# Moving work across phase boundaries on the scalar, vector and tensor queues: the first part's copy-out, the second part's first one-hot step, and the tail of the last sweep

A Trainium2 kernel in raw Bass, reviewed for correctness before it was run.

## The reference

~~~python
import numpy as np
import jax
import jax.numpy as jnp
def _softmax(x, axis=-1):
    return jax.nn.softmax(x, axis=axis)
def _gelu(x):
    return jax.nn.gelu(x, approximate=True)
def _silu(x):
    return jax.nn.silu(x)
def _sigmoid(x):
    return jax.nn.sigmoid(x)
def _layernorm(x, axis=-1, eps=1e-05):
    m = jnp.mean(x, axis=axis, keepdims=True)
    v = jnp.var(x, axis=axis, keepdims=True)
    return (x - m) / jnp.sqrt(v + eps)
def _scatter_add(tgt, idx, src, axis=0):
    return tgt.at[idx].add(src)
def _segment_sum(src, seg, n):
    return jax.ops.segment_sum(src, seg, n)
kernel_name = 'mk_gnn_ffn_d1_gnn_r32_d017de'
def setup_inputs(seed: int=0):
    np.random.seed(seed)
    _w = jnp.asarray
    def _rec_inputs():
        import jax
        import jax.numpy as jnp
        _gk = jax.random.key(seed)
        x = -0.000125 + 0.9999 * jax.random.normal(jax.random.fold_in(_gk, 1), (2048, 512), jnp.float32)
        src = jax.random.randint(jax.random.fold_in(_gk, 2), (32768,), 0, 2048, jnp.int32)
        dst = jnp.minimum((2048 * jax.random.uniform(jax.random.fold_in(_gk, 3), (32768,)) ** 2.0).astype(jnp.int32), 65535)
        _o = jnp.argsort(dst, stable=True)
        src = src[_o]
        dst = dst[_o]
        edge_weight = jax.random.uniform(jax.random.fold_in(_gk, 12), (32768,), jnp.float32, 0.0, 0.999998)
        return (x, src, dst, edge_weight)
    x, src, dst, edge_weight = _rec_inputs()
    def _L0_gnn_setup():
        import jax, jax.numpy as jnp
        import numpy as np
        N_NODES = 2048
        N_EDGES = 16384
        FEAT_DIM = 512
        EMBED_DIM = 512
        key = jax.random.key(seed)
        k1, k2, k3, k4, k5 = jax.random.split(key, 5)
        x = jax.random.normal(k1, (N_NODES, FEAT_DIM), dtype=jnp.float32)
        limit = float(np.sqrt(6.0 / (EMBED_DIM + FEAT_DIM)))
        weight = jax.random.uniform(k2, (EMBED_DIM, FEAT_DIM), dtype=jnp.float32, minval=-limit, maxval=limit)
        row = jax.random.randint(k3, (N_EDGES,), 0, N_NODES, dtype=jnp.int64)
        col = jax.random.randint(k4, (N_EDGES,), 0, N_NODES, dtype=jnp.int64)
        vals = jax.random.uniform(k5, (N_EDGES,), dtype=jnp.float32)
        return {'x': x, 'weight': weight, 'row': row, 'col': col, 'vals': vals}
    _L0_gnn_all = _L0_gnn_setup()
    _L0_gnn_in = {k: v for k, v in _L0_gnn_all.items() if k in ('weight',)}
    del _L0_gnn_all
    def _L0_ffn_setup():
        import jax, jax.numpy as jnp
        import numpy as np
        D_MODEL, D_FF, N_EXPERTS, TOP_K = (512, 64, 8, 2)
        key = jax.random.key(seed)
        ks = jax.random.split(key, 7)
        B, S = (2, 64)
        x = jax.random.normal(ks[0], (B, S, D_MODEL), dtype=jnp.float32)
        s1 = 1.0 / np.sqrt(D_MODEL)
        s2 = 1.0 / np.sqrt(D_FF)
        Wg = jax.random.normal(ks[1], (D_MODEL, N_EXPERTS), dtype=jnp.float32) * s1
        bg = jnp.zeros((N_EXPERTS,), dtype=jnp.float32)
        W1 = jax.random.normal(ks[2], (N_EXPERTS, D_MODEL, D_FF), dtype=jnp.float32) * s1
        b1 = jax.random.normal(ks[3], (N_EXPERTS, D_FF), dtype=jnp.float32) * s1
        W2 = jax.random.normal(ks[4], (N_EXPERTS, D_FF, D_MODEL), dtype=jnp.float32) * s2
        b2 = jax.random.normal(ks[5], (N_EXPERTS, D_MODEL), dtype=jnp.float32) * s2
        return {'x': x, 'Wg': Wg, 'bg': bg, 'W1': W1, 'b1': b1, 'W2': W2, 'b2': b2}
    _L0_ffn_all = _L0_ffn_setup()
    _L0_ffn_in = {k: v for k, v in _L0_ffn_all.items() if k in ('Wg', 'bg', 'W1', 'b1', 'W2', 'b2')}
    del _L0_ffn_all
    return {'x': x, 'src': src, 'dst': dst, 'edge_weight': edge_weight, 'L0_gnn_weight': _L0_gnn_in['weight'], 'L0_ffn_Wg': _L0_ffn_in['Wg'], 'L0_ffn_bg': _L0_ffn_in['bg'], 'L0_ffn_W1': _L0_ffn_in['W1'], 'L0_ffn_b1': _L0_ffn_in['b1'], 'L0_ffn_W2': _L0_ffn_in['W2'], 'L0_ffn_b2': _L0_ffn_in['b2']}
def reference(x, src, dst, edge_weight, L0_gnn_weight, L0_ffn_Wg, L0_ffn_bg, L0_ffn_W1, L0_ffn_b1, L0_ffn_W2, L0_ffn_b2):
    import jax
    import jax.numpy as jnp
    def _L0_gnn_ref(x, weight, row, col, vals):
        import jax, jax.numpy as jnp
        import numpy as np
        N_NODES = 2048
        N_EDGES = 16384
        FEAT_DIM = 512
        EMBED_DIM = 512
        h = jnp.einsum('nf,ef->ne', x, weight)
        msgs = vals[:, None] * h[col]
        out = jax.ops.segment_sum(msgs, row, num_segments=N_NODES)
        return out
    def _L0_ffn_ref(x, Wg, bg, W1, b1, W2, b2):
        import jax, jax.numpy as jnp
        import numpy as np
        D_MODEL, D_FF, N_EXPERTS, TOP_K = (512, 64, 8, 2)
        B, S, D = x.shape
        xt = x.reshape(B * S, D)
        gate_logits = xt @ Wg + bg
        gate_scores = jax.nn.softmax(gate_logits, axis=-1)
        topk_scores, topk_idx = jax.lax.top_k(gate_scores, TOP_K)
        topk_scores = topk_scores / jnp.sum(topk_scores, axis=-1, keepdims=True)
        combine = jnp.sum(jax.nn.one_hot(topk_idx, N_EXPERTS, dtype=xt.dtype) * topk_scores[..., None], axis=1)
        h = jax.nn.gelu(jnp.einsum('td,edf->etf', xt, W1) + b1[:, None, :], approximate=False)
        expert_out = jnp.einsum('etf,efd->etd', h, W2) + b2[:, None, :]
        out = jnp.einsum('te,etd->td', combine, expert_out)
        return out.reshape(B, S, D)
    x = x + _L0_gnn_ref(_layernorm(x, axis=-1), L0_gnn_weight, src, dst, edge_weight)
    x = x + _L0_ffn_ref(_layernorm(x, axis=-1)[None], L0_ffn_Wg, L0_ffn_bg, L0_ffn_W1, L0_ffn_b1, L0_ffn_W2, L0_ffn_b2)[0]
    return x
_drawn_inputs = setup_inputs
def setup_inputs(seed=0):
    import zlib
    import numpy as np
    out = dict(_drawn_inputs(seed))
    spreads = {'L0_ffn_bg': (0.0, 0.1)}
    factors = {'L0_ffn_b1': 8.0}
    for name, (base, spread) in spreads.items():
        noise = np.random.default_rng([zlib.crc32(name.encode()), seed]).standard_normal(out[name].shape)
        drawn = base * np.exp(spread * noise) if base else spread * noise
        out[name] = jnp.asarray(drawn.astype(out[name].dtype))
    for name, factor in factors.items():
        out[name] = (out[name] * factor).astype(out[name].dtype)
    return out
~~~

## The kernel before

This version passed the check below.

Parts that the change does not touch are left out, as marked.

~~~python
import concourse.bass as bass
from concourse import mybir
from contextlib import ExitStack
F32 = mybir.dt.float32
F16 = mybir.dt.float16
I32 = mybir.dt.int32
U32 = mybir.dt.uint32
ALU = mybir.AluOpType
ACT = mybir.ActivationFunctionType
AX = mybir.AxisListType
P = 128
N, D, E = 2048, 512, 32768
NE, FF = 8, 64
NB = N // P
KD = D // P
KF = NE * FF // P
T = E // P
RB = 4
PARTS = 2
CT = (T * 3 // 8, T * 5 // 8)
C0 = (0, CT[0])
GT = (7, 11)
GTM = max(GT)
CAP = tuple(g * P for g in GT)
Q = tuple(NB * g for g in GT)
Q0 = (0, Q[0])
QM = max(Q)
STEP = 8
STEPS = tuple(c // STEP for c in CT)
S0 = (0, STEPS[0])
TI = 4
SUB = tuple(tuple(min(TI, g - t) for t in range(0, g, TI)) for g in GT)
SUBS = tuple(len(n) for n in SUB)
SLOTS = 2 * GTM
SLOT0 = ((GTM - GT[0], GTM), (0, GTM))
OUTER = GTM - GT[0]
INNER = 2 * GT[0]
FOLDED = 2
assert FOLDED * TI == 2 * KD and all(n == TI for n in SUB[1][:FOLDED])
assert OUTER * 2 * D == 4 * STEP * P and 3 * NB * T + RB * T <= INNER * 2 * D
STACK = 96
SC_W = 4096.0
SC_X = 256.0
SC_M = 256.0
SC_H = 256.0
SC_C = 256.0
EPS = 1e-5
MAGIC = float(0x5F3759DF)
# ... lines 49 to 71 left out
def gnn_moe(nc, x, src, dst, w, wg, gate_w, gate_b, w1, b1, w2, b2, out, h_dram, cap=CAP):
    ctx = ExitStack()
    with ctx:
        def sb(name, shape, dt):
            return ctx.enter_context(nc.sbuf_tensor(name, shape, dt))
        def sem(name):
            return ctx.enter_context(nc.semaphore(name))
# ... lines 79 to 163 left out
        bank = [ctx.enter_context(nc.psum_tensor(f"bank{i}", [P, D], F32)) for i in range(8)]
        H_BANK, X_BANK = (0, 1), (6, 7)
        SUM_BANK = (0, 1)
        SORT_BANK = (2, 3, 4, 5)
# ... lines 168 to 199 left out
        block = ctx.enter_context(nc.Block())
        def wait(eng, semaphore, value):
            if not isinstance(value, int) or value > 0:
                eng.wait_ge(semaphore, value)
        def wait_alone(eng, semaphore, value):
# ... lines 205 to 207 left out
            eng.wait_ge(semaphore, value)
        def sweep(eng, body, start, loops, stop, order=None, per=0):
            n = start
            for a, b in (*loops, (stop, stop)):
# ... lines 212 to 222 left out
        NODES = (0, ((2, STEPS[0] - 2),), NB)
        DOUBLE = (STEPS[1] - NB + 2)
        FIRST = (0, ((2, DOUBLE), (DOUBLE, NB - 4)), NB)
        SECOND = (0, ((6, NB - 2),), NB + 3)
        def h_at(t, at):
            if at < INNER:
                return rows[:, bass.ds(t + OUTER, 1), :].rearrange("p o d -> p (o d)")
            return result[:, t - INNER, :].bitcast(F16)
        @block.sync
        def _(sp):
            sp.dma_start(src_i[:, :], src.rearrange("(p c) -> p c", p=P)).then_inc(s_src, 16)
            xv = x.rearrange("(b p) d -> p b d", p=P)
            for q in range(4):
                sp.dma_start(acc[:, 4 * q:4 * q + 4, :], xv[:, 4 * q:4 * q + 4, :]).then_inc(s_x[q], 16)
                if q == 0:
                    sp.dma_start(wg_in[:, :, :], wg.rearrange("(k p) f -> p k f", p=P)).then_inc(s_wg, 16)
# ... lines 239 to 247 left out
            sp.dma_start(b1_col[:, :], b1.rearrange("e f -> (e f)").rearrange("(k p) -> p k", p=P),
                         allow_slow_non_contiguous=True).then_inc(s_small, 16)
            sp.wait_ge(consts_made, 1)
            for row in range(0, STACK, 32):
                sp.dma_start(b2_in[row:row + NE, :], b2).then_inc(s_small, 16)
            def store_h(t, h, at):
                sp.wait_ge(h_split, t + 1)
                sp.dma_start(h_dram[bass.ds(t * P, P), :], h_at(t, at)).then_inc(h_stored, 16)
            sweep(sp, store_h, 0, ((0, INNER),), NB)
            def store(b, h, at):
                sp.wait_ge(result_made, b + 1)
                sp.dma_start(out[bass.ds(b * P, P), :], result[:, h, :]).then_inc(stored[h], 16)
            sweep(sp, store, 0, ((0, NB),), NB)
            for h in range(2):
                sp.wait_ge(stored[h], 16 * NB // 2)
            sp.wait_ge(h_stored, 16 * NB)
        @block.gpsimd
        def _(g):
# ... lines 266 to 278 left out
            own(nc.gpsimd.memset(at16[:, :, :, :], 0.0))
            nc.gpsimd.memset(share16[:, :, :, :], 0.0).then_inc(consts_made, 1)
            own(nc.gpsimd.iota(iota[:, :], pattern=[[1, P]], base=0, channel_multiplier=0,
                               allow_small_or_imprecise_dtypes=True))
# ... lines 283 to 321 left out
            with g.If(spill > 0):
                with g.Fori(0, T) as t:
                    g.wait_ge(sp_read, t * NB + 1)
                    nc.gpsimd.tensor_copy(spill_at[:, :], dst_i[:, bass.ds(t, 1)]).then_inc(sp_idx, 1)
                    wait_alone(g, sp_idx, t + 1)
                    g.indirect_dma_start(spill_rows[:, :], None, h_dram[:, :],
                                         bass.IndirectOffsetOnAxis(ap=spill_at[:, 0:1], axis=0)).then_inc(sp_got, 16)
            sweep(g, gather, NB, ((NB, 2 * NB),), 2 * NB)
        @block.scalar
        def _(a):
            own = Order(a, act, wait_alone)
            for q in range(3):
# ... lines 334 to 338 left out
                four = slice(4 * q, 4 * q + 4)
                own(nc.scalar.activation(neg_mean[:, four], sums[:, four], ACT.Copy, scale=-1.0 / D))
                for b in tiles:
                    own(nc.scalar.activation(xn[:, b % 2, :], acc[:, b, :], ACT.Square, bias=neg_mean[:, b:b + 1],
                                             accum_out=squares[:, b:b + 1]))
            nc.scalar.activation(sums[:, 0:1], neg_mean[:, 0:1], ACT.Copy).then_inc(squares_made, 1)
            for k in range(KD):
                a.wait_ge(wgT_moved, k + 1)
                nc.scalar.activation(wgT[:, 0, k, :], bank[4 + k][:, :], ACT.Copy, scale=SC_M).then_inc(wgT_hi, 1)
            a.wait_ge(unfit_summed, 1)
            nc.scalar.activation(spill_i[:, :], bank[1][:, 0:1], ACT.Copy).then_inc(spill_known, 1)
            a.wait_ge(rstd_made, 1)
            def rows_of(t, h):
                wait(a, xnT_moved, t - 1)
                nc.scalar.activation(xn[:, h, :], acc[:, bass.ds(t, 1), :].rearrange("p o d -> p (o d)"),
                                     ACT.Identity, bias=shift[:, bass.ds(t, 1)], scale=rstd[:, bass.ds(t, 1)])\
                  .then_inc(xn_made, 1)
            def transposed_hi(t, h):
                a.wait_ge(xnT_moved, t + 1)
                wait(a, h_summed, t - 1)
                nc.scalar.activation(xnT[:, h, 0, :, :].rearrange("p k n -> p (k n)"), bank[X_BANK[h]][:, :],
                                     ACT.Copy, scale=SC_X).then_inc(xnT_hi, 1)
            def places_low(c, s, h):
                a.wait_ge(plain_made, s + (S0[c] + 1))
                for j in range(STEP):
                    last = nc.scalar.activation(rows_oh[h][:, 3, j // TI, :, j % TI], plain_oh[:, h, j // TI, :, j % TI],
                                                ACT.Copy, scale=w_low[:, bass.ds(s * STEP + (C0[c] + j), 1)])
                last.then_inc(low_made, 1)
            def node(t, h, at):
                if at < NB - 1:
                    transposed_hi(t + 1, 1 - h)
                if at < NB - 2:
                    rows_of(t + 2, h)
                if at < STEPS[0] - 1:
                    places_low(0, t + 1, 1 - h)
                a.wait_ge(h_summed, t + 1)
                nc.scalar.activation(h_at(t, at)[:, 0:D], bank[H_BANK[h]][:, :],
                                     ACT.Copy, scale=SC_H / (SC_X * SC_M)).then_inc(h_hi, 1)
            rows_of(0, 0)
            rows_of(1, 1)
            transposed_hi(0, 0)
            places_low(0, 0, 0)
            sweep(a, node, *NODES)
            def copy_part(c):
                a.wait_ge(part_sorted, c + 1)
                for f in range(4):
                    nc.scalar.activation(sorted_f[:, f, Q0[c]:Q0[c] + Q[c]], bank[SORT_BANK[f]][:, 0:Q[c]], ACT.Copy)\
                      .then_inc(part_copied, 1)
                a.wait_ge(part_copied, 4 * (c + 1))
            def stage(n, h, at):
                c = at // NB
                first = bass.ds(n * GT[c] + (Q0[c] - c * NB * GT[c]), GT[c])
                wait(a, sums_done, n - 1)
                nc.scalar.activation(at16[:, h, :, 0:GT[c]], sorted_f[:, 1:4, first], ACT.Copy)
                nc.scalar.activation(at_i[:, h, 0:GT[c]], sorted_f[:, 0, first], ACT.Copy).then_inc(staged, 1)
            def times_ratio(n, h, sub):
                pe_tiles = (n - (h + NB)) * (8 * TI) + (16 * TI + 8 * NB * SUB[0][sub])
                a.wait_ge(gathered[h][sub], pe_tiles)
                wait(a, folded, (n - NB) * FOLDED + (sub - 1))
                for t in range(TI):
                    last = nc.scalar.activation(ratio_rows[:, sub, t, :], rows[:, SLOT0[1][h] + sub * TI + t, 0:D],
                                                ACT.Copy, scale=ratio[:, bass.ds((n - NB) * GT[1] + (sub * TI + t), 1)])
                last.then_inc(ratio_rows_made, 1)
            copy_part(0)
            stage(0, 0, 0)
            stage(1, 1, 1)
            def first_sweep(n, h, at):
                if at < DOUBLE:
                    places_low(1, n * 2 + 2, 0)
                    places_low(1, n * 2 + 3, 1)
                elif at < NB - 4:
                    places_low(1, n + (DOUBLE + 2), h)
                elif at == NB - 2:
                    copy_part(1)
                stage(n + 2, h, at + 2)
            places_low(1, 0, 0)
            places_low(1, 1, 1)
            sweep(a, first_sweep, *FIRST)
            a.wait_ge(s_small, 96)
            a.wait_ge(ratio_made, 1)
            for sub in range(FOLDED):
                times_ratio(NB, 0, sub)
            def second_sweep(p, h, at):
                b, d, bh = p - 1, p - 2, 1 - h
                row = acc[:, bass.ds(p, 1), :].rearrange("p o d -> p (o d)") if at < NB else None
                if 2 <= at < NB + 2:
                    a.wait_ge(shareT_moved, d + 1)
                    nc.scalar.activation(shareT[:, h, :], bank[SHARE_T][0:STACK, 0:P // 2].bitcast(F16), ACT.Copy)\
                      .then_inc(shareT_made, 1)
                if at < NB - 1:
                    times_ratio(p + (NB + 1), bh, 0)
                if 1 <= at < NB + 1:
                    a.wait_ge(yT_moved, b + 1)
                    nc.scalar.activation(xnT[:, bh, 0, :, :].rearrange("p k n -> p (k n)"), bank[XT2][:, :],
                                         ACT.Copy, scale=SC_X).then_inc(yT_hi, 1)
                if 2 <= at < NB + 2:
                    a.wait_ge(shared_made, d + 1)
                    nc.scalar.activation(sharedT[:, h, 0, :, :].rearrange("p k n -> p (k n)"), shared[:, h, :],
                                         ACT.Copy).then_inc(shared_hi, 1)
                if at < NB - 2:
                    stage(p + (NB + 2), h, NB)
                if at < NB:
                    wait_alone(a, mean_known, p + 1)
                    nc.scalar.activation(xn[:, h, :], row, ACT.Square, bias=neg_mean[:, h:h + 1],
                                         accum_out=squares[:, h:h + 1]).then_inc(squares2_made, 1)
                if 1 <= at < NB + 1:
                    a.wait_ge(top_known, b + 1)
                    nc.scalar.activation(tanh_half[:, bh, :], lead[:, bh, :], ACT.Tanh, scale=0.5).then_inc(tanh_done, 1)
                if at < NB - 1:
                    times_ratio(p + (NB + 1), bh, 1)
                if at < NB:
                    wait_alone(a, shift_known, p + 1)
                    nc.scalar.activation(xn[:, h, :], row, ACT.Identity, bias=shift[:, h:h + 1],
                                         scale=rstd[:, h:h + 1]).then_inc(y_made, 1)
                if 1 <= at < NB + 1:
                    a.wait_ge(up_done, b + 1)
# ... lines 455 to 460 left out
        def _(v):
# ... lines 462 to 479 left out
            for r in range(NB // RB):
                some = slice(r * RB, (r + 1) * RB)
                nc.vector.tensor_tensor_scan(counted[:, some, :].rearrange("p b c -> p (b c)"), keep,
                                             onehot[:, some, :].rearrange("p b c -> p (b c)"),
                                             0.0, ALU.mult, ALU.add).then_inc(onehot_made, 1)
            nc.vector.tensor_scalar(local_i[:, :], src_i[:, :], P - 1, None, ALU.bitwise_and)
            part = [slice(C0[c], C0[c] + CT[c]) for c in range(PARTS)]
# ... lines 487 to 510 left out
            own(nc.vector.tensor_scalar(slot_i[:, 1, :], rank_i[:, :], 7, None, ALU.logical_shift_right))
            nc.vector.tensor_tensor(unfit16[:, :], unfit_sum[:, 0:1], unfit_sum[:, 1:2], ALU.add).then_inc(unfit_made, 1)
            own(nc.vector.tensor_scalar(slot_i[:, 0, :], rank_i[:, :], P - 1, None, ALU.bitwise_and))
            own(nc.vector.tensor_tensor(first_tile[:, :], first_tile[:, :], slot_i[:, 1, :], ALU.add))
# ... lines 515 to 541 left out
            def h_low(t, h, at):
                v.wait_ge(h_hi, t + 1)
                nc.vector.scalar_tensor_tensor(h_at(t, at)[:, D:2 * D], bank[H_BANK[h]][:, :], SC_H / (SC_X * SC_M),
                                               h_at(t, at)[:, 0:D], ALU.mult, ALU.subtract).then_inc(h_split, 1)
            def spread(tiles, groups, ti, width):
                return tiles.rearrange("p (g t) -> p g t", t=ti).unsqueeze(2).to_broadcast([P, groups, width, ti])
            def repeated(table, groups, width, ti):
                return table[:, 0:width, :].unsqueeze(1).to_broadcast([P, groups, width, ti])
            def places_plain(c, s, h):
                wait(v, places_used, s + (S0[c] - 1))
                G = STEP // TI
                at = bass.ds(s * STEP + C0[c], STEP)
                nc.vector.tensor_tensor(plain_oh[:, h], repeated(iota_t, G, P, TI), spread(slot[:, 0, at], G, TI, P),
                                        ALU.is_equal).then_inc(plain_made, 1)
            def places(c, s, h):
                G = STEP // TI
                at = bass.ds(s * STEP + C0[c], STEP)
                nc.vector.tensor_tensor(tile_oh[:, h, :, 0:Q[c], :], repeated(iota_t, G, Q[c], TI),
                                        spread(slot[:, 1, at], G, TI, Q[c]), ALU.is_equal)
                v.wait_ge(plain_made, s + (S0[c] + 1))
                for f in range(3):
                    last = nc.vector.tensor_tensor(rows_oh[h][:, f], plain_oh[:, h], spread(field[:, f, at], G, TI, P),
                                                   ALU.mult)
                last.then_inc(places_made, 1)
            def node(t, h, at):
                if at < STEPS[0] - 1:
                    places_plain(0, t + 1, 1 - h)
                if at < NB - 1:
                    transposed_low(t + 1, 1 - h)
                if at > 0:
                    h_low(t - 1, 1 - h, at - 1)
                if at < STEPS[0] - 1:
                    places(0, t + 1, 1 - h)
            places_plain(0, 0, 0)
            places(0, 0, 0)
            transposed_low(0, 0)
            sweep(v, node, *NODES)
            h_low(NB - 1, 1, NB - 1)
            def select_plain(n, h, at):
                v.wait_ge(staged, n + 1)
                wait(v, wsel_made, n)
                G = SUBS[at // NB]
                nc.vector.tensor_tensor(plain_sel[:, 0:G, :, :], repeated(iota_t, G, P, TI),
                                        spread(at16[:, h, 0, 0:G * TI], G, TI, P), ALU.is_equal)\
                  .then_inc(sel_made, 1)
            def select(n, h, at, half):
                G = SUBS[at // NB]
# ... lines 589 to 597 left out
            def fold(n, h, sub):
                v.wait_ge(ratio_rows_made, (n - NB) * FOLDED + (sub + 1))
                low = rows[:, SLOT0[1][h] + sub * TI:SLOT0[1][h] + (sub + 1) * TI, D:2 * D]
                nc.vector.tensor_tensor(low, low, ratio_rows[:, sub, :, :], ALU.add).then_inc(folded, 1)
            def add_messages(n, b, h):
                v.wait_ge(sums_done, n + 1)
                row = acc[:, bass.ds(b, 1), :].rearrange("p o d -> p (o d)")
                nc.vector.scalar_tensor_tensor(row, bank[SUM_BANK[h]][:, :], 1.0 / (SC_W * SC_H), row,
                                               ALU.mult, ALU.add).then_inc(sums_read, 1)
            def places_all(s, h):
                places_plain(1, s, h)
                places(1, s, h)
            places_all(0, 0)
            places_all(1, 1)
            select_all(0, 0, 0)
            def first_sweep(n, h, at):
                select_all(n + 1, 1 - h, at + 1)
                if at < DOUBLE:
                    places_all(n * 2 + 2, 0)
                    places_all(n * 2 + 3, 1)
                elif at < NB - 4:
                    places_all(n + (DOUBLE + 2), h)
                add_messages(n, n, h)
            sweep(v, first_sweep, *FIRST)
            v.wait_ge(sums_read, NB)
            v.wait_ge(part_copied, 4 * PARTS)
            own(nc.vector.tensor_scalar(ratio_den[:, :], sorted_f[:, 2, Q0[1]:], 0.0, None, ALU.is_equal))
            own(nc.vector.tensor_tensor(ratio_den[:, :], ratio_den[:, :], sorted_f[:, 2, Q0[1]:], ALU.add))
            own(nc.vector.reciprocal(ratio_den[:, :], ratio_den[:, :]))
            nc.vector.tensor_tensor(ratio[:, :], ratio_den[:, :], sorted_f[:, 3, Q0[1]:], ALU.mult).then_inc(ratio_made, 1)
# ... lines 628 to 631 left out
            with v.If(spill > 0):
# ... lines 633 to 635 left out
                with v.Fori(0, T) as t:
                    v.wait_ge(sp_sel, t * (2 * NB + 1) + 1)
                    nc.vector.tensor_copy(spill_src[:, :], src_i[:, bass.ds(t, 1)]).then_inc(sp_sel, 1)
                    with v.Fori(0, NB) as b:
                        turn = t * NB + b
                        v.wait_ge(sp_sel, turn * 2 + t + 2)
                        for half in range(2):
                            last = nc.vector.tensor_scalar(spill_sel[:, half, :], iota[:, :], spill_src[:, 0:1],
                                                           spill_w[:, half, bass.ds(t, 1)], ALU.is_equal, ALU.mult)
                        last.then_inc(sp_sel, 1)
                        v.wait_ge(sp_sel, turn * 2 + t + 3)
                        nc.vector.tensor_scalar(spill_src[:, :], spill_src[:, :], -float(P), None, ALU.add)\
                          .then_inc(sp_sel, 1)
                        v.wait_ge(sp_sum, turn + 1)
                        row = acc[:, bass.ds(b, 1), :].rearrange("p o d -> p (o d)")
                        nc.vector.scalar_tensor_tensor(row, bank[GATE][:, :], 1.0 / (SC_W * SC_H), row,
                                                       ALU.mult, ALU.add).then_inc(sp_read, 1)
                v.wait_ge(sp_read, T * NB + 1)
            def second_sweep(p, h, at):
                b, d, bh = p - 1, p - 2, 1 - h
                row = acc[:, bass.ds(p, 1), :].rearrange("p o d -> p (o d)") if at < NB else None
                if 3 <= at:
                    v.wait_ge(down_done, p - 2)
                    if at >= 5:
                        v.wait_ge(stored[bh], (p - (3 + bh)) * 8)
                    nc.vector.scalar_tensor_tensor(result[:, bh, :], bank[DOWN][:, :], 1.0 / (SC_C * SC_M),
                                                   acc[:, bass.ds(p - 3, 1), :].rearrange("p o d -> p (o d)"),
                                                   ALU.mult, ALU.add).then_inc(result_made, 1)
                if at < NB - 1:
                    select_all(p + (NB + 1), bh, NB)
                if 2 <= at < NB + 2:
                    v.wait_ge(hidden_made, d + 1)
                    v.wait_ge(spread_done, d + 1)
                    nc.vector.tensor_tensor(shared[:, h, :], hidden[:, h, :], bank[SHARE][:, :], ALU.mult)\
                      .then_inc(shared_made, 1)
                if 1 <= at < NB + 1:
                    v.wait_ge(yT_hi, b + 1)
                    nc.vector.scalar_tensor_tensor(xnT[:, bh, 1, :, :].rearrange("p k n -> p (k n)"), bank[XT2][:, :],
                                                   SC_X, xnT[:, bh, 0, :, :].rearrange("p k n -> p (k n)"),
                                                   ALU.mult, ALU.subtract).then_inc(yT_split, 1)
                if at < NB - 1:
                    fold(p + (NB + 1), bh, 0)
                if at < NB:
                    v.wait_ge(sums_done, p + (NB + 1))
                    nc.vector.scalar_tensor_tensor(row, bank[SUM_BANK[h]][:, :], 1.0 / (SC_W * SC_H), row,
                                                   ALU.mult, ALU.add, accum_out=sums[:, h:h + 1]).then_inc(sums_read, 1)
                    v.wait_ge(sums_read, p + (NB + 1))
                    nc.vector.tensor_scalar(neg_mean[:, h:h + 1], sums[:, h:h + 1], -1.0 / D, None, ALU.mult)\
                      .then_inc(mean_known, 1)
                if 1 <= at < NB + 1:
                    v.wait_ge(gate_done, b + 1)
                    own(nc.vector.scalar_tensor_tensor(logits[:, bh, :], bank[GATE][:, 0:NE], 1.0 / (SC_X * SC_M),
                                                       gate_bias[:, :], ALU.mult, ALU.add), alone=True)
                    own(nc.vector.max(top[:, bh, :], logits[:, bh, :]))
                    nc.vector.tensor_tensor(lead[:, bh, :], top[:, bh, 0:1], top[:, bh, 1:2], ALU.subtract)\
                      .then_inc(top_known, 1)
                    own(nc.vector.max_index(top_at[:, bh, :], top[:, bh, :], logits[:, bh, :]))
                    nc.vector.tensor_copy(top_f[:, bh, :], top_at[:, bh, 0:2])
                if 2 <= at < NB + 2:
                    v.wait_ge(shared_hi, d + 1)
                    nc.vector.tensor_tensor(sharedT[:, h, 1, :, :].rearrange("p k n -> p (k n)"), shared[:, h, :],
                                            sharedT[:, h, 0, :, :].rearrange("p k n -> p (k n)"), ALU.subtract)\
                      .then_inc(shared_split, 1)
                if at < NB:
                    v.wait_ge(squares2_made, p + 1)
                    own(nc.vector.tensor_scalar(var[:, h:h + 1], squares[:, h:h + 1], 1.0 / D, EPS, ALU.mult, ALU.add))
                    rsqrt_newton(rstd[:, h:h + 1], var[:, h:h + 1], newton[:, h:h + 1])
                    nc.vector.tensor_tensor(shift[:, h:h + 1], neg_mean[:, h:h + 1], rstd[:, h:h + 1], ALU.mult)\
                      .then_inc(shift_known, 1)
                if 1 <= at < NB + 1:
                    v.wait_ge(tanh_done, b + 1)
                    nc.vector.tensor_scalar(top_share[:, bh, 0:1], tanh_half[:, bh, :], 0.5 * SC_C, 0.5 * SC_C,
                                            ALU.mult, ALU.add)
                    own(nc.vector.tensor_scalar(top_share[:, bh, 1:2], tanh_half[:, bh, :], -0.5 * SC_C, 0.5 * SC_C,
                                                ALU.mult, ALU.add))
                    nc.vector.tensor_scalar(share[:, bh, :], iota8[:, :], top_f[:, bh, 0:1], top_share[:, bh, 0:1],
                                            ALU.is_equal, ALU.mult)
                    own(nc.vector.tensor_scalar(second_share[:, bh, :], iota8[:, :], top_f[:, bh, 1:2],
                                                top_share[:, bh, 1:2], ALU.is_equal, ALU.mult))
                    own(nc.vector.tensor_tensor(share[:, bh, :], share[:, bh, :], second_share[:, bh, :], ALU.add))
                    own(nc.vector.tensor_copy(share16[:, bh, 0:2, 0:NE],
                                              share[:, bh, :].unsqueeze(1).to_broadcast([P, 2, NE])))
                    nc.vector.tensor_tensor(share16[:, bh, 2, 0:NE], share[:, bh, :], share16[:, bh, 0, 0:NE],
                                            ALU.subtract).then_inc(share_made, 1)
                if at < NB - 1:
                    fold(p + (NB + 1), bh, 1)
            sweep(v, second_sweep, *SECOND, order=own, per=2 * (3 + 8 + 4))
        @block.tensor
        def _(pe):
            def split_product(out_ap, pairs, more=()):
                terms = [t for (lh, ll), (rh, rl) in pairs for t in ((lh, rh), (lh, rl), (ll, rh))] + list(more)
                for n, (left, right) in enumerate(terms):
                    last = nc.tensor.matmul(out_ap, left, right, start=(n == 0), stop=(n == len(terms) - 1))
                return last
            pe.wait_ge(consts_made, 1)
# ... lines 731 to 755 left out
            def transpose_node(t, h):
                pe.wait_ge(xn_made, t + 1)
                wait(pe, xnT_split, t - 1)
                for k in range(KD):
                    last = nc.tensor.transpose(bank[X_BANK[h]][:, k * P:(k + 1) * P], xn[:, h, k * P:(k + 1) * P],
                                               ident[:, :])
                last.then_inc(xnT_moved, 1)
            def move(c, s, h, start=False, stop=False):
                pe.wait_ge(places_made, s + (S0[c] + 1))
                pe.wait_ge(low_made, s + (S0[c] + 1))
# ... lines 766 to 771 left out
                if stop:
                    pe.wait_ge(xnT_split, NB if c else STEPS[0])
                    nc.tensor.matmul(bank[7][:, 0:P], ones[:, :], ones[:, :], start=True, stop=True)\
                        .then_inc(part_sorted, 1)
            def node(t, h, at):
                if at < NB - 1:
                    transpose_node(t + 1, 1 - h)
                pe.wait_ge(xnT_split, t + 1)
                wait(pe, h_split, t - 1)
                split_product(bank[H_BANK[h]][:, :],
                              [((xnT[:, h, 0, k, :], xnT[:, h, 1, k, :]), (wgT[:, 0, k, :], wgT[:, 1, k, :]))
                               for k in range(KD)]).then_inc(h_summed, 1)
                if at < STEPS[0]:
                    move(0, t, h, start=at == 0, stop=at == STEPS[0] - 1)
            transpose_node(0, 0)
            sweep(pe, node, *NODES)
            def messages(n, h, at, sub):
                c = at // NB
                if sub == 0:
                    pe.wait_ge(wsel_made, n + 1)
                    wait(pe, sums_read, n - 1)
                before = 8 * NB * (SUB[0][sub] if sub < SUBS[0] else 0) if c else 0
                tiles = SUB[c][sub]
                pe.wait_ge(gathered[h][sub], (n - (h + c * NB)) * (8 * tiles) + (16 * tiles + before))
                products = ((0, 0), (0, 1), (1, 0))
                if c and sub < FOLDED:
                    products = products[:2]
                    pe.wait_ge(folded, (n - NB) * FOLDED + (sub + 1))
                for t in range(tiles):
                    for half, cols in products:
                        last = nc.tensor.matmul(bank[SUM_BANK[h]][:, :], wsel[:, h, half, sub, :, t],
                                                rows[:, SLOT0[c][h] + sub * TI + t, cols * D:(cols + 1) * D],
                                                start=(sub == 0 and t == 0 and half == 0 and cols == 0),
                                                stop=(sub == SUBS[c] - 1 and t == tiles - 1 and half == 1))
                if sub == SUBS[c] - 1:
                    last.then_inc(sums_done, 1)
            pe.wait_ge(part_copied, 4)
            pe.wait_ge(h_split, NB)
            def first_sweep(n, h, at):
                if at < DOUBLE:
                    move(1, n * 2, 0, start=at == 0)
                    messages(n, h, at, 0)
                    move(1, n * 2 + 1, 1)
                    messages(n, h, at, 1)
                else:
                    messages(n, h, at, 0)
                    if at < NB - 2:
                        move(1, n + DOUBLE, h, stop=at == NB - 3)
                    messages(n, h, at, 1)
            sweep(pe, first_sweep, *FIRST)
            pe.wait_ge(part_copied, 8)
            pe.wait_ge(spill_known, 1)
            spill = pe.value_load(spill_i[0:1, 0:1], min_val=0, max_val=E)
            with pe.If(spill > 0):
                with pe.Fori(0, T) as t:
                    wait_alone(pe, sp_got, t * 16 + 16)
                    with pe.Fori(0, NB) as b:
                        turn = t * NB + b
                        pe.wait_ge(sp_sel, turn * 2 + t + 3)
                        pe.wait_ge(sp_read, turn + 1)
                        split_product(bank[GATE][:, :], [((spill_sel[:, 0, :], spill_sel[:, 1, :]),
                                                          (spill_rows[:, 0:D], spill_rows[:, D:2 * D]))])\
                            .then_inc(sp_sum, 1)
            pe.wait_ge(weights_split, 4)
            def second_sweep(p, h, at):
                b, d, bh = p - 1, p - 2, 1 - h
                if at < NB:
                    messages(p + NB, h, NB, 0)
                if 2 <= at < NB + 2:
                    pe.wait_ge(share_made, d + 1)
                    wait(pe, shareT_made, d)
                    nc.tensor.transpose(bank[SHARE_T][0:STACK, 0:P // 2].bitcast(F16),
                                        share16[:, h].rearrange("p s e -> p (s e)"), ident16[:, :])\
                        .then_inc(shareT_moved, 1)
                if at < NB:
                    messages(p + NB, h, NB, 1)
                if 2 <= at < NB + 2:
                    pe.wait_ge(shareT_made, d + 1)
                    wait(pe, shared_made, d)
                    for k in range(KF):
                        last = nc.tensor.matmul(bank[SHARE][:, k * P:(k + 1) * P], expert_rows[:, k, :],
                                                shareT[:, h, :], start=True, stop=True)
                    last.then_inc(spread_done, 1)
                if 1 <= at < NB + 1:
                    pe.wait_ge(y_made, b + 1)
                    wait(pe, yT_split, b)
                    for k in range(KD):
                        last = nc.tensor.transpose(bank[XT2][:, k * P:(k + 1) * P], xn[:, bh, k * P:(k + 1) * P],
                                                   ident[:, :])
                    last.then_inc(yT_moved, 1)
                if at < NB:
                    messages(p + NB, h, NB, 2)
                if 1 <= at < NB + 1:
                    pe.wait_ge(yT_split, b + 1)
                    halves_of = [(xnT[:, bh, 0, k, :], xnT[:, bh, 1, k, :]) for k in range(KD)]
                    split_product(bank[GATE][:, 0:NE], [(halves_of[k], (gws[:, 0, k, :], gws[:, 1, k, :]))
                                                        for k in range(KD)]).then_inc(gate_done, 1)
                    wait(pe, hidden_made, b)
                    for f in range(KF):
                        cols = slice(f * P, (f + 1) * P)
                        last = split_product(bank[UP][:, cols], [((w1s[:, 0, k, cols], w1s[:, 1, k, cols]), halves_of[k])
                                                                 for k in range(KD)])
                    last.then_inc(up_done, 1)
                if 2 <= at < NB + 2:
                    pe.wait_ge(shared_split, d + 1)
                    wait(pe, result_made, d)
                    split_product(bank[DOWN][:, :],
                                  [((sharedT[:, h, 0, k, :], sharedT[:, h, 1, k, :]),
                                    (w2s[:, 0, k, :], w2s[:, 1, k, :])) for k in range(KF)],
                                  more=[(shareT[:, h, :], b2s[:, :])]).then_inc(down_done, 1)
            sweep(pe, second_sweep, *SECOND)
_INS = ['x', 'src', 'dst', 'edge_weight', 'L0_gnn_weight', 'L0_ffn_Wg', 'L0_ffn_bg', 'L0_ffn_W1', 'L0_ffn_b1',
        'L0_ffn_W2', 'L0_ffn_b2']
def kernel(**inputs):
    import numpy as _np
    import concourse.bacc as _bacc
# ... lines 888 to 891 left out
    for name in _INS:
        a = _np.ascontiguousarray(inputs[name])
        arrays[f"in_{name}_dram"] = a
        args.append(nc.dram_tensor(f"in_{name}_dram", a.shape, _mybir.dt.from_np(a.dtype), kind="ExternalInput").ap())
    out = nc.dram_tensor("out_dram", (N, D), _mybir.dt.float32, kind="ExternalOutput").ap()
    h_dram = nc.dram_tensor("h_dram", (N, 2 * D), _mybir.dt.float16, kind="Internal").ap()
# ... lines 898 to 901 left out
~~~

## The change

The change fills idle time at two boundaries of the hand-synchronised kernel. The copy of the sorted first part, the first two stages and the second part's first one-hot step move into the last trips of the node sweep, so the tensor engine can start sorting part 1 while the last h rows are still being split and stored. In the last sweep, the final node's share transpose and spread move one trip earlier, ahead of the previous node's down product. The vector engine's second-to-last result write moves behind the last node's shared split, so the final chain is shorter.

~~~diff
--- before.py
+++ after.py
@@ -363,23 +363,8 @@
                 for j in range(STEP):
                     last = nc.scalar.activation(rows_oh[h][:, 3, j // TI, :, j % TI], plain_oh[:, h, j // TI, :, j % TI],
                                                 ACT.Copy, scale=w_low[:, bass.ds(s * STEP + (C0[c] + j), 1)])
                 last.then_inc(low_made, 1)
-            def node(t, h, at):
-                if at < NB - 1:
-                    transposed_hi(t + 1, 1 - h)
-                if at < NB - 2:
-                    rows_of(t + 2, h)
-                if at < STEPS[0] - 1:
-                    places_low(0, t + 1, 1 - h)
-                a.wait_ge(h_summed, t + 1)
-                nc.scalar.activation(h_at(t, at)[:, 0:D], bank[H_BANK[h]][:, :],
-                                     ACT.Copy, scale=SC_H / (SC_X * SC_M)).then_inc(h_hi, 1)
-            rows_of(0, 0)
-            rows_of(1, 1)
-            transposed_hi(0, 0)
-            places_low(0, 0, 0)
-            sweep(a, node, *NODES)
             def copy_part(c):
                 a.wait_ge(part_sorted, c + 1)
                 for f in range(4):
                     nc.scalar.activation(sorted_f[:, f, Q0[c]:Q0[c] + Q[c]], bank[SORT_BANK[f]][:, 0:Q[c]], ACT.Copy)\
@@ -390,19 +375,37 @@
                 first = bass.ds(n * GT[c] + (Q0[c] - c * NB * GT[c]), GT[c])
                 wait(a, sums_done, n - 1)
                 nc.scalar.activation(at16[:, h, :, 0:GT[c]], sorted_f[:, 1:4, first], ACT.Copy)
                 nc.scalar.activation(at_i[:, h, 0:GT[c]], sorted_f[:, 0, first], ACT.Copy).then_inc(staged, 1)
+            def node(t, h, at):
+                if at < NB - 1:
+                    transposed_hi(t + 1, 1 - h)
+                if at < NB - 2:
+                    rows_of(t + 2, h)
+                if at < STEPS[0] - 1:
+                    places_low(0, t + 1, 1 - h)
+                elif at == NB - 3:
+                    copy_part(0)
+                    stage(0, 0, 0)
+                    stage(1, 1, 1)
+                elif at == NB - 1:
+                    places_low(1, 0, 0)
+                a.wait_ge(h_summed, t + 1)
+                nc.scalar.activation(h_at(t, at)[:, 0:D], bank[H_BANK[h]][:, :],
+                                     ACT.Copy, scale=SC_H / (SC_X * SC_M)).then_inc(h_hi, 1)
+            rows_of(0, 0)
+            rows_of(1, 1)
+            transposed_hi(0, 0)
+            places_low(0, 0, 0)
+            sweep(a, node, *NODES)
             def times_ratio(n, h, sub):
                 pe_tiles = (n - (h + NB)) * (8 * TI) + (16 * TI + 8 * NB * SUB[0][sub])
                 a.wait_ge(gathered[h][sub], pe_tiles)
                 wait(a, folded, (n - NB) * FOLDED + (sub - 1))
                 for t in range(TI):
                     last = nc.scalar.activation(ratio_rows[:, sub, t, :], rows[:, SLOT0[1][h] + sub * TI + t, 0:D],
                                                 ACT.Copy, scale=ratio[:, bass.ds((n - NB) * GT[1] + (sub * TI + t), 1)])
                 last.then_inc(ratio_rows_made, 1)
-            copy_part(0)
-            stage(0, 0, 0)
-            stage(1, 1, 1)
             def first_sweep(n, h, at):
                 if at < DOUBLE:
                     places_low(1, n * 2 + 2, 0)
                     places_low(1, n * 2 + 3, 1)
@@ -410,9 +413,8 @@
                     places_low(1, n + (DOUBLE + 2), h)
                 elif at == NB - 2:
                     copy_part(1)
                 stage(n + 2, h, at + 2)
-            places_low(1, 0, 0)
             places_low(1, 1, 1)
             sweep(a, first_sweep, *FIRST)
             a.wait_ge(s_small, 96)
             a.wait_ge(ratio_made, 1)
@@ -571,8 +573,12 @@
                 if at > 0:
                     h_low(t - 1, 1 - h, at - 1)
                 if at < STEPS[0] - 1:
                     places(0, t + 1, 1 - h)
+                elif at == NB - 2:
+                    places_plain(1, 0, 0)
+                elif at == NB - 1:
+                    places(1, 0, 0)
             places_plain(0, 0, 0)
             places(0, 0, 0)
             transposed_low(0, 0)
             sweep(v, node, *NODES)
@@ -606,9 +612,8 @@
                                                ALU.mult, ALU.add).then_inc(sums_read, 1)
             def places_all(s, h):
                 places_plain(1, s, h)
                 places(1, s, h)
-            places_all(0, 0)
             places_all(1, 1)
             select_all(0, 0, 0)
             def first_sweep(n, h, at):
                 select_all(n + 1, 1 - h, at + 1)
@@ -650,18 +655,20 @@
                         row = acc[:, bass.ds(b, 1), :].rearrange("p o d -> p (o d)")
                         nc.vector.scalar_tensor_tensor(row, bank[GATE][:, :], 1.0 / (SC_W * SC_H), row,
                                                        ALU.mult, ALU.add).then_inc(sp_read, 1)
                 v.wait_ge(sp_read, T * NB + 1)
+            def finish(p, bh, at):
+                v.wait_ge(down_done, p - 2)
+                if at >= 5:
+                    v.wait_ge(stored[bh], (p - (3 + bh)) * 8)
+                nc.vector.scalar_tensor_tensor(result[:, bh, :], bank[DOWN][:, :], 1.0 / (SC_C * SC_M),
+                                               acc[:, bass.ds(p - 3, 1), :].rearrange("p o d -> p (o d)"),
+                                               ALU.mult, ALU.add).then_inc(result_made, 1)
             def second_sweep(p, h, at):
                 b, d, bh = p - 1, p - 2, 1 - h
                 row = acc[:, bass.ds(p, 1), :].rearrange("p o d -> p (o d)") if at < NB else None
-                if 3 <= at:
-                    v.wait_ge(down_done, p - 2)
-                    if at >= 5:
-                        v.wait_ge(stored[bh], (p - (3 + bh)) * 8)
-                    nc.vector.scalar_tensor_tensor(result[:, bh, :], bank[DOWN][:, :], 1.0 / (SC_C * SC_M),
-                                                   acc[:, bass.ds(p - 3, 1), :].rearrange("p o d -> p (o d)"),
-                                                   ALU.mult, ALU.add).then_inc(result_made, 1)
+                if 3 <= at and at != NB + 1:
+                    finish(p, bh, at)
                 if at < NB - 1:
                     select_all(p + (NB + 1), bh, NB)
                 if 2 <= at < NB + 2:
                     v.wait_ge(hidden_made, d + 1)
@@ -695,8 +702,10 @@
                     v.wait_ge(shared_hi, d + 1)
                     nc.vector.tensor_tensor(sharedT[:, h, 1, :, :].rearrange("p k n -> p (k n)"), shared[:, h, :],
                                             sharedT[:, h, 0, :, :].rearrange("p k n -> p (k n)"), ALU.subtract)\
                       .then_inc(shared_split, 1)
+                if at == NB + 1:
+                    finish(p, bh, at)
                 if at < NB:
                     v.wait_ge(squares2_made, p + 1)
                     own(nc.vector.tensor_scalar(var[:, h:h + 1], squares[:, h:h + 1], 1.0 / D, EPS, ALU.mult, ALU.add))
                     rsqrt_newton(rstd[:, h:h + 1], var[:, h:h + 1], newton[:, h:h + 1])
@@ -805,12 +814,17 @@
                                                 stop=(sub == SUBS[c] - 1 and t == tiles - 1 and half == 1))
                 if sub == SUBS[c] - 1:
                     last.then_inc(sums_done, 1)
             pe.wait_ge(part_copied, 4)
-            pe.wait_ge(h_split, NB)
             def first_sweep(n, h, at):
-                if at < DOUBLE:
-                    move(1, n * 2, 0, start=at == 0)
+                if at == 0:
+                    move(1, 0, 0, start=True)
+                    move(1, 1, 1)
+                    pe.wait_ge(h_split, NB)
+                    messages(n, h, at, 0)
+                    messages(n, h, at, 1)
+                elif at < DOUBLE:
+                    move(1, n * 2, 0)
                     messages(n, h, at, 0)
                     move(1, n * 2 + 1, 1)
                     messages(n, h, at, 1)
                 else:
@@ -832,27 +846,31 @@
                         split_product(bank[GATE][:, :], [((spill_sel[:, 0, :], spill_sel[:, 1, :]),
                                                           (spill_rows[:, 0:D], spill_rows[:, D:2 * D]))])\
                             .then_inc(sp_sum, 1)
             pe.wait_ge(weights_split, 4)
+            def transpose_shares(d, h):
+                pe.wait_ge(share_made, d + 1)
+                wait(pe, shareT_made, d)
+                nc.tensor.transpose(bank[SHARE_T][0:STACK, 0:P // 2].bitcast(F16),
+                                    share16[:, h].rearrange("p s e -> p (s e)"), ident16[:, :])\
+                    .then_inc(shareT_moved, 1)
+            def spread_shares(d, h):
+                pe.wait_ge(shareT_made, d + 1)
+                wait(pe, shared_made, d)
+                for k in range(KF):
+                    last = nc.tensor.matmul(bank[SHARE][:, k * P:(k + 1) * P], expert_rows[:, k, :],
+                                            shareT[:, h, :], start=True, stop=True)
+                last.then_inc(spread_done, 1)
             def second_sweep(p, h, at):
                 b, d, bh = p - 1, p - 2, 1 - h
                 if at < NB:
                     messages(p + NB, h, NB, 0)
-                if 2 <= at < NB + 2:
-                    pe.wait_ge(share_made, d + 1)
-                    wait(pe, shareT_made, d)
-                    nc.tensor.transpose(bank[SHARE_T][0:STACK, 0:P // 2].bitcast(F16),
-                                        share16[:, h].rearrange("p s e -> p (s e)"), ident16[:, :])\
-                        .then_inc(shareT_moved, 1)
+                if 2 <= at < NB + 1:
+                    transpose_shares(d, h)
                 if at < NB:
                     messages(p + NB, h, NB, 1)
-                if 2 <= at < NB + 2:
-                    pe.wait_ge(shareT_made, d + 1)
-                    wait(pe, shared_made, d)
-                    for k in range(KF):
-                        last = nc.tensor.matmul(bank[SHARE][:, k * P:(k + 1) * P], expert_rows[:, k, :],
-                                                shareT[:, h, :], start=True, stop=True)
-                    last.then_inc(spread_done, 1)
+                if 2 <= at < NB + 1:
+                    spread_shares(d, h)
                 if 1 <= at < NB + 1:
                     pe.wait_ge(y_made, b + 1)
                     wait(pe, yT_split, b)
                     for k in range(KD):
@@ -871,8 +889,11 @@
                         cols = slice(f * P, (f + 1) * P)
                         last = split_product(bank[UP][:, cols], [((w1s[:, 0, k, cols], w1s[:, 1, k, cols]), halves_of[k])
                                                                  for k in range(KD)])
                     last.then_inc(up_done, 1)
+                if at == NB:
+                    transpose_shares(b, bh)
+                    spread_shares(b, bh)
                 if 2 <= at < NB + 2:
                     pe.wait_ge(shared_split, d + 1)
                     wait(pe, result_made, d)
                     split_product(bank[DOWN][:, :],
~~~

## The check

The check is the build for the chip, then a run in the instruction-level simulator with its race detector on. The run must end, and the outputs must be finite and agree with the reference within bounds. The ways it can end:

A. it passes
B. a data race: two accesses to the same memory (SBUF, PSUM or DRAM) that nothing orders, a PSUM bank conflict among them
C. a semaphore race: a wait that different increments can meet, or an increment or clear that is not ordered with a wait and can change what the wait sees
D. deadlock or hang: instructions wait on each other for ever, whether the build finds the cycle, the simulator stops, or the run times out
E. NaN or inf turns up in an output or on the way
F. wrong values: finite, but they differ from the reference by more than the check allows
G. a read of memory that was never written or still holds another tile's data, or an access out of bounds
H. the build refuses the kernel: no space, an operand or instruction that the hardware rules do not allow, or a check of the builder such as low-precision accumulation
I. the chip stops the program with an error

## The review, before the run

Constants: NB=16, STEPS=(12,20), S0=(0,12), C0=(0,96), DOUBLE=6, INNER=14, OUTER=4. `NODES` unrolls trips 10 to 15, so the new branches at 13, 14 and 15 use plain integers.

**Scalar, node 13.** `copy_part(0)` waits `part_sorted >= 1`, which the tensor engine raises in node 11. That move needs `places_made` and `low_made` at 12, both produced in trip 10, and `xnT_split >= 12`. Nothing there depends on scalar node 13, so there is no cycle. The copies read banks 2 to 5 while the node sweep uses banks 0, 1, 6 and 7. The `part_sorted` increment rides on a matmul behind the sort, and matmuls complete in order.

**Stages 0 and 1.** They follow `a.wait_ge(part_copied, 4 * (c + 1))`, and their `sums_done` waits are void. The `at16` memset is ordered through `consts_made`, the tensor engine and `xnT_moved`. `staged` now rises before the last h rows exist. The gather must therefore have its own `h_stored` wait. That code is not shown, but the old `staged` did not cover the stores or the low halves either, so the wait had to exist already.

**Part 1, step 0.**
- `places_plain(1, 0, 0)` at vector trip 14 waits `places_used >= 11`, so moves 0 to 10 are done. Move 10 was the last reader of `rows_oh[0]` and `tile_oh[:, 0]`. It had itself waited for the 11th `low_made` and `places_made`, which frees `plain_oh[:, 0]`.
- `plain_made` reaches 13, and scalar trip 15 and vector trip 15 wait for exactly that.
- Scalar 15 needs vector 14, which needs `h_hi >= 14` from scalar 13 and `xnT_hi >= 16` from scalar 14. This is acyclic.
- By the size asserts, `rows_oh` takes the eight outer slots of `rows`. `h_at` writes slots 4 to 17 and then `result`. The two do not overlap.
- Steps 0 and 1 are each still issued once: step 0 in the node sweep, step 1 after it. Counters stay at s + 13.

**Tensor, first sweep.** `part_copied >= 4` precedes the starting move into banks 2 to 5. `pe.wait_ge(h_split, NB)` still precedes the first `messages`, which writes bank 0. Move (1,1) needs `places_used >= 12` on the vector side and the counters at 14. None of these depends on `messages`. Steps 2 to 11 come at trips 1 to 5, and 12 to 19 at trips 6 to 13.

**Tail, tensor trip 16.**
- Shares 14 run in the usual place, shares 15 after `up_done` reaches 16.
- `share_made >= 16` comes from vector 16. It needs spread 15 counts, gate 16 and tanh 16, all available before this point.
- Transpose 15 waits `shareT_made >= 15`, so the transpose bank is free.
- Spread 15 waits `shareT_made >= 16`. Scalar 17 gives that without needing down product 14.
- It also waits `shared_made >= 15`, so the share bank is free.
- `shareT[:, 1]` was last read by down product 13, earlier in the tensor queue. Down product 14 reads half 0.

**Tail, vector trip 17.** Vector 17 now needs `spread_done >= 16`, raised at tensor 16, then `shared_hi >= 16`. `finish` needs `down_done >= 15` and `stored[0] >= 112`, which is seven stores. It raises `result_made` to 15, which down product 15 waits for. Trip 18 raises it to 16. Leaving `finish` at the head would only have delayed the chain.

**Other checks.** `finish` uses no `own`, so `per` is unchanged. Operands, shapes and arithmetic are the same. Every moved counter has one incrementing engine.

**Least trust:** hidden aliases of `sorted_f`, `tile_oh` or `plain_oh` with a buffer live through nodes 13 to 15. The visible asserts point only to `rows` and a weight-sized buffer, and the same one-hot buffers were already live earlier in that sweep.

A 0.90, B 0.04, C 0.01, D 0.02, E 0.005, F 0.01, G 0.005, H 0.005, I 0.005

Forecast: A

## The result

The version passed the check.

## Which parts matter

Each of these was run through the same check:

- the change without its part at lines 367 to 394 (from `def node(t, h, at):`) of the kernel before: deadlocked ("DeadlockException: Deadlock detected! / simulate(): machine quiescent with 20 timeline(s) still parked — deadlock: /   core 0 I-2110: parked on SemWait { wait: SyncWait { sync_type: semaphore, id: 147, ant_name: Some("staged"), wait_mode: sem_ge_imm, wait_value: Some(1), wait_reg: None }, receive_overhead_ns: 7 }")
- the change without its part at lines 836 to 875 (from `def second_sweep(p, h, at):`) of the kernel before: passed the check

## Why

The version passed. Its moved waits can all be met, and the counts agree with the places the calls now have.

**Scalar node sweep.** `elif at == NB - 3` puts `copy_part(0)`, `stage(0, 0, 0)` and `stage(1, 1, 1)` in trip 13. The wait `a.wait_ge(part_sorted, c + 1)` is met by the tensor engine's trip 11. That trip needs the twelfth `places_made` and `low_made`, both issued in trip 10 of the vector and scalar sweeps. `a.wait_ge(part_copied, 4 * (c + 1))` then orders the stage reads behind the copies.

**The run without lines 367 to 394.** The old `node` came back, while the other parts of the change still deleted `copy_part(0)`, both stages and `places_low(1, 0, 0)` from their old places. None of the four was issued at all. The waits follow from the code:
- Vector: after `places_all(1, 1)` comes `select_all(0, 0, 0)`, whose `v.wait_ge(staged, n + 1)` is 1 at n = 0. The raise of `plain_made` to 15 comes behind it, in trip 0 of the vector's first sweep.
- Scalar: in trip 0 of its first sweep, `places_low(1, n * 2 + 2, 0)` waits for `plain_made` 2 + 12 + 1 = 15. `stage(n + 2, h, at + 2)`, the first remaining increment of `staged`, stands behind that.
- Tensor: `pe.wait_ge(part_copied, 4)` is never met.

The tool named "staged" with value 1. It did not name the engine, and the gather's own wait is among the lines left out. This run shows that insertion and deletion belong together. It does not test whether trip 13 is the only workable place.

**Part 1, step 0.** Scalar trip 15 issues `places_low(1, 0, 0)` ahead of its `h_hi` increment to 16, and waits for `plain_made` 13. Vector trip 14 supplies that with `places_plain(1, 0, 0)`, ahead of `h_low(NB - 1, 1, NB - 1)`, which waits for `h_hi` 16. Had the vector call stayed in `places_all(0, 0)`, behind that `h_low`, each engine would have held what the other waited for. That slip was not run.

**Tensor, first sweep.** `pe.wait_ge(part_copied, 4)` still precedes `move(1, 0, 0, start=True)`, so the scalar reads of banks 2 to 5 end before the sort overwrites them. `pe.wait_ge(h_split, NB)` still precedes the first `messages`, which writes bank 0, read earlier by `h_low`. That move also waits for `low_made` 13, which scalar trip 15 raises behind the scalar's own wait for `part_copied` 4 in trip 13, so the copies are ordered before it by that path too. Moving the first wait down as well was not run.

**Tail.** At tensor trip 16, `transpose_shares(b, bh)` waits for `share_made` 16. The vector raises that behind `v.wait_ge(gate_done, b + 1)`, and the tensor raises `gate_done` 16 earlier in the same trip. Placed above the gate product, the call would have deadlocked (not run). The transpose bank is free at `shareT_made` 15 and the share bank at `shared_made` 15, both from trip 16.

**The run without lines 836 to 875.** The old tensor order with the vector's later `finish` also passed. Transpose and spread 15 then sit in tensor trip 17, ahead of down product 15. They wait for nothing that `finish` raises, so the vector's `spread_done` 16 still arrives. The hoist is thus not needed for correctness. The opposite mix, new tensor order with the old `finish` place, was not run.

**Not settled.** `staged` now rises before the last h rows are stored, and gathered tiles go into slots of `rows` that also held h. The gather's wait on the stores is in lines left out. The passing check, its race detector included, is what vouches for it. No timing is shown, so whether the change saves time is open.

## On a chip

The Trainium skill's PSUM page says that two engines on one bank and quadrant at once raise an error on the chip and corrupt data, so the early copy of banks 2 to 5 rests there on the same `part_copied` and `part_sorted` waits that the simulator followed. Nothing shown is a run on a chip, and no measured time supports the intended gain.

## The review in hindsight

The review forecast A and was right. The deciding step was counting step 0 of part 1 across two queues: `plain_made` reaches 13 at vector trip 14, and "Scalar 15 needs vector 14, which needs `h_hi >= 14` from scalar 13 and `xnT_hi >= 16` from scalar 14. This is acyclic." That rules out the cycle through `h_hi` 16 that a vector call left in its old place would have made.

The tail count was also correct. The run with the old tensor order does not test "Leaving `finish` at the head would only have delayed the chain": it ran the other mix, so that sentence remains unrun.

The review said that steps 0 and 1 are each still issued once. It did not spell out the same check for `copy_part(0)` and the two stages, which is where the run with a part left out deadlocked. The gather's wait on the stores was argued from the earlier version rather than read, and the review said so.

## What to carry to other kernels

When a call moves between phases of a hand-synchronised kernel, check that deletion and insertion both happened and that the call is issued exactly once. One missing `copy_part(0)` and two missing stages left the run parked on `staged`. Then list, per engine, what stands before the moved wait and before the increment that meets it. A reordering on one queue may be independent of its partner on another, as the passing run with the old tensor tail shows, so count the semaphores for each queue separately.
